# A change to a kernel

A Trainium2 kernel in raw Bass. Each change is traced through the code before it is run; then its result is given, and at the end why.

## The inputs

From the reference program:

~~~python
kernel_name = 'mk_cond_resid_d2_seqx_r8_9a8d7d'
~~~

The reference program's inputs, by name, type and shape:

~~~text
x: float32 [128, 32, 256]
itok_Bx257_0_4111: int32 [128, 257]
itok_B_37_3939: int32 [128]
itok_B_0_7: int32 [128]
fside_8xS_0: float32 [8, 32]
L0_cond_Wq: float32 [256, 256]
L0_cond_Wk: float32 [128, 256]
L0_cond_Wv: float32 [128, 256]
L0_cond_Wo: float32 [256, 256]
L0_cond_q_norm_scale: float32 [32]
L0_cond_k_norm_scale: float32 [32]
L0_cond_k_blocks: float32 [4112, 4, 16, 32]
L0_cond_v_blocks: float32 [4112, 4, 16, 32]
L1_cond_weights: float32 [8, 32, 32]
~~~

## The kernel

This version passes the check below. Parts that the changes do not touch are left out, as marked.

~~~python
from contextlib import ExitStack
import concourse.bass as bass
from concourse import mybir
ALU = mybir.AluOpType
ACT = mybir.ActivationFunctionType
AX = mybir.AxisListType.X
F32 = mybir.dt.float32
BF16 = mybir.dt.bfloat16
I32 = mybir.dt.int32
I16 = mybir.dt.int16
P = 128
B, T, D = 128, 32, 256
G, M, HD = 4, 2, 32
HALF = HD // 2
GH = G * HD
BLOCK = 16
NBLK = 257
CBLK = 16 * NBLK
WINDOW = 128
TILES = B * T // P
SEEN_AT = 7
K_SCATTERS, Q_SCATTERS = 14, 5
BT = P // T
ROW = 2 * GH
PAIR = 2
NR = 80
WIN = PAIR * NR
NSUB = 8
NW = 3
JW = WINDOW // BLOCK + 3
RB = BLOCK // PAIR
RING = 8
LAG = 1
GT = 4
NGRP = TILES // GT
SCALE = float(D) ** -0.5
EPS = 1e-6
BIG = 2.0 ** 100
MISS = 131072.0
MAGIC = 12582912.0
INV2PI = 0.15915494309189535
TWO_PI = (6.28125, 0.00193500518798828125, 3.019915981956753e-07)
HALF_PI = 1.5707963267948966
PI_IN = 3.1415925
CONST_COLS = [("iota", NBLK), ("upos", WIN), ("inv", HALF), ("jwin", JW), ("tcol", 1), ("batch", 1), ("oprow", RB), ("eps", 1),
              ("ident", P), ("dmask", T), ("blk1", P), ("bdm", BT), ("earlier", 5 * P)]
CO = {}
NCONST = 0
# ... lines 49 to 51 left out
def attention_kernel(nc, xT, x, table, p0, p0T, subj, wkvT, wqT, woT, qs, ks, cache, wsub, consts, sel4, out):
    blk_dram = nc.dram_tensor("block_scratch", [B, JW], F32, kind="Internal").ap()
    ws_dram = nc.dram_tensor("subject_scratch", [B, HD * (HD + 1)], F32, kind="Internal").ap()
    merged = nc.dram_tensor("merged_blocks", [B * NW * BLOCK, ROW], F32, kind="Internal").ap()
    mask_dram = nc.dram_tensor("mask_scratch", [TILES, T, BT, WIN], BF16, kind="Internal").ap()
    with ExitStack() as ctx:
        def sb(name, shape, dt=F32):
            return ctx.enter_context(nc.sbuf_tensor(name, shape, dt))
        def sem(name):
            return ctx.enter_context(nc.semaphore(name))
        bank = [ctx.enter_context(nc.psum_tensor(f"bank{i}", [P, 512], F32)) for i in range(8)]
        cst = sb("cst", [P, NCONST])
        sel4_sb = sb("sel4_sb", [BT, P])
        wkv = sb("wkv", [P, 2, 2 * GH])
        wq = sb("wq", [P, 2, 2 * GH])
# ... lines 67 to 95 left out
        gidx = sb("gidx", [NR, 2, B], I32)
        gcur = [sb(f"gcur{i}", [NR, 2, BT], I32) for i in range(2)]
        dabs = sb("dabs", [P, NW, BLOCK])
        sel16 = sb("sel16", [P, BLOCK])
        dst_bt = sb("dst_bt", [P, T])
        sidx = sb("sidx", [P, TILES], I32)
        subj_i = sb("subj_i", [P, 1], I32)
        small_i = sb("small_i", [BT, 2, TILES], I32)
        small = sb("small", [BT, 2, TILES])
        pos = sb("pos", [P, TILES])
        par = sb("par", [P, TILES])
# ... lines 107 to 114 left out
        ccss = {w: (sb(f"cc_{w}", [P, TILES, HD]), sb(f"ss_{w}", [P, TILES, HD])) for w in "kq"}
        mask = [sb(f"mask{i}", [P, BT, WIN], BF16) for i in range(2)]
        wsg = sb("wsg", [P, TILES, HD + 1])
        sq = sb("sq", [P, 2, GT * 2 * GH])
# ... lines 119 to 128 left out
        blk_st = [nrm_rb[:, :, :, :].rearrange("p a k n -> p (a k n)"),
                  kv_all[:, :, :, :, :].rearrange("p r a b c -> p (r a b c)")]
        qbd = [sb(f"qbd{i}", [P, BT, M, P]) for i in range(2)]
        tflat = trig[:, :, :, :].rearrange("p a t d -> p (a t d)")
        kT, sm, pr = ([tflat[:, (2 * a + i) * 2 * WIN:(2 * a + i + 1) * 2 * WIN].rearrange("p (m w) -> p m w", m=2)
                       for i in range(2)] for a in range(3))
        nmax = [sb(f"nmax{i}", [P, M]) for i in range(2)]
        pT = [sb(f"pT{i}", [P, PAIR, M, P]) for i in range(2)]
        rsum = [sb(f"rsum{i}", [P, BT * M]) for i in range(2)]
        rinv = sb("rinv", [P, BT * M])
        rdiag = rb[:, 0, 0:256].rearrange("p (a t) -> p a t", t=T)
        oT = rb[:, 0, 256:512].rearrange("p (m b t) -> p m b t", m=M, b=BT)
        rbc = rb[:, 0, 512:768].rearrange("p (a t) -> p a t", t=T)
        xin = [a[:, 0:D] for a in (tab, junk)]
        x1 = [nrm[:, i, 0:D] for i in range(2)]
        ob = [nrm[:, i, D:2 * D] for i in range(2)]
        wbd = [sb(f"wbd{i}", [P, BT, HD]) for i in range(2)]
        def c(name):
            return cst[:, CO[name][0]:CO[name][1]]
        ident = c("ident")
        cst_in = sem("cst_in")
# ... lines 150 to 198 left out
        old_in = [sem(f"old_in{i}") for i in range(RING)]
        win_in = [sem(f"win_in{i}") for i in range(RING)]
        gcur_done = sem("gcur_done")
        pool_passed = sem("pool_passed")
        dve_passed = sem("dve_passed")
        kt_ps = sem("kt_ps")
        kt_done = sem("kt_done")
        s_done = sem("s_done")
        sm_done = sem("sm_done")
        exp_done = sem("exp_done")
        pt_ps = sem("pt_ps")
        pt_done = sem("pt_done")
        pv_done = sem("pv_done")
        rinv_done = sem("rinv_done")
# ... lines 213 to 226 left out
        proj_bank = [(bank[a], bank[a + 1]) for a in (0, 2, 6)]
        def alone(eng, sem_):
            eng.sem_inc(sem_, 1)
        def sizes(cnt):
            heads = G if cnt < NGRP else 2 * G
            return cnt % 2, "k" if cnt < NGRP else "q", heads, GT * heads * HD, cnt % NGRP
        def rope_a(eng, cnt):
            k, w, heads, n, grp = sizes(cnt)
            eng.wait_ge(nrm_done, cnt + 1)
            if cnt >= 2:
                eng.wait_ge(rope_done, cnt - 1)
            a = nrm[:, k, 0:n].rearrange("p (t h d) -> p t h d", t=GT, h=heads)
            cc = ccss[w][0][:, grp * GT:(grp + 1) * GT, :].rearrange("p t (o d) -> p t o d", o=1)\
                .broadcast_to([P, GT, heads, HD])
            eng.tensor_tensor(ra[:, k, 0:n].rearrange("p (t h d) -> p t h d", t=GT, h=heads), a, cc, ALU.mult)\
                .then_inc(ra_done, 1)
        def runs(emit):
            def driver(eng):
                emit(0, True, False)
                with eng.Fori(1, B // 8 - 1) as it:
                    emit(it, False, False)
                emit(B // 8 - 1, False, True)
            return driver
        @block.sync
        def _(sp):
# ... lines 252 to 255 left out
            def load_xt(grp):
                sp.dma_start(qT[:, grp * GT:(grp + 1) * GT, :, :], xT[:, grp * GT:(grp + 1) * GT, :, :]).then_inc(xt_in[grp], 16)
# ... lines 258 to 268 left out
            sp.wait_ge(ws_stored, 16)
            for q in range(BT):
                sp.dma_start(wsg[q * HD:(q + 1) * HD, :, :],
                             ws_dram.rearrange("(i q) (c e) -> q c i e", q=BT, c=HD)[q]).then_inc(ws_in, 16)
            sp.wait_ge(blk_out[0], 16)
            for grp in range(6, NGRP):
                load_xt(grp)
            sp.wait_ge(mask_out, 16 * BT)
            def load_mask(tile, k):
                for g in range(G):
                    sp.dma_start(mask[k][g * T:(g + 1) * T, :, :].rearrange("t q w -> t (q w)"),
                                 mask_dram[bass.ds(tile, 1), :, :, :].rearrange("i t q w -> (i t) (q w)"))\
                        .then_inc(mask_in[k], 16)
            def load_x(tile, k):
                sp.dma_start(xin[k][:, :], x[bass.ts(tile, P), :]).then_inc(x_in[k], 16)
            def step(it, first, last_):
                for k in range(2):
                    tile = it * 2 + k
                    if not last_:
                        sp.wait_ge(sm_done, tile * 4 + 4)
                        load_mask(tile + 2, k)
                        sp.wait_ge(x1_done, tile + 1)
                        load_x(tile + 2, k)
                    sp.wait_ge(ob_done, tile + 1)
                    sp.dma_start(out[bass.ts(tile, P), :], ob[k][:, :]).then_inc(o_out[k], 16)
# ... lines 294 to 300 left out
        def _(pool):
# ... lines 302 to 309 left out
            def fetch_blocks(i, w):
                pool.indirect_dma_start(blk_st[i], None, cache.rearrange("(r a) c -> r (a c)", a=BLOCK),
                                        bass.IndirectOffsetOnAxis(ap=blk_i[:, w:w + 1], axis=0),
                                        bounds_check=CBLK - 1, oob_is_err=False).then_inc(blk_in[i], 16)
            def store_blocks(i, w):
                pool.wait_ge(blk_in[i], 16)
                pool.dma_start(merged.rearrange("(b w o) c -> b w (o c)", w=NW, o=BLOCK)[:, w, :], blk_st[i])\
                    .then_inc(blk_out[w], 16)
# ... lines 318 to 322 left out
            def tables(w, sc_):
                cc, ss = ccss[w]
                lo_b, hi_b = (sc_[:, h * HALF:(h + 1) * HALF].rearrange("p (o d) -> p o d", o=1)
                              .broadcast_to([P, TILES, HALF]) for h in range(2))
                pool.tensor_tensor(cc[:, :, 0:HALF], cs[:, :, :], lo_b, ALU.mult)
                pool.tensor_tensor(cc[:, :, HALF:HD], cs[:, :, :], hi_b, ALU.mult)
                pool.tensor_tensor(ss[:, :, 0:HALF], minus_sn[:, :, :], hi_b, ALU.mult)
                pool.tensor_tensor(ss[:, :, HALF:HD], sn[:, :, :], lo_b, ALU.mult).then_inc(rope_rdy, 1)
# ... lines 331 to 336 left out
            def scatter(i):
                if i % GT == 0:
                    pool.wait_ge(rope_done, i // GT + 1)
                    pool.wait_ge(vcopy, 2 * (i // GT) + 2)
                pool.indirect_dma_start(merged, bass.IndirectOffsetOnAxis(ap=sidx[:, i:i + 1], axis=0), kvn[:, i, :], None,
                                        bounds_check=B * NW * BLOCK - 1, oob_is_err=False).then_inc(scat, 16)
# ... lines 343 to 353 left out
            def gather_old(index, k):
                pool.indirect_dma_start(kv[k][0:NR, :, :, :].rearrange("p a b c -> p (a b c)"), None,
                                        cache.rearrange("(r a) c -> r (a c)", a=PAIR),
                                        bass.IndirectOffsetOnAxis(ap=index, axis=0),
                                        bounds_check=CBLK * RB - 1, oob_is_err=False).then_inc(old_in[k], 16)
            def gather_new(index, k):
                pool.indirect_dma_start(kv[k][0:NR, :, :, :].rearrange("p a b c -> p (a b c)"), None,
                                        merged.rearrange("(r a) c -> r (a c)", a=PAIR),
                                        bass.IndirectOffsetOnAxis(ap=index, axis=0),
                                        bounds_check=B * NW * RB - 1, oob_is_err=False).then_inc(win_in[k], 16)
            pool.wait_ge(gidx_rdy, 1)
            pool.wait_ge(zeroed, 8)
# ... lines 366 to 368 left out
            for n in range(RING - LAG):
                pool.wait_ge(old_in[n], 16)
                gather_new(gidx[:, 1, n:n + 1], n)
                if n + 4 < RING:
                    gather_old(gidx[:, 0, n + 4:n + 5], n + 4)
            def step(it, first, last_):
                for k in range(2):
                    tile = it * 2 + k
                    if not last_:
                        pool.wait_ge(gcur_done, tile + 1)
                    for j in range(4):
                        if not last_:
                            pool.wait_ge(pv_done, tile * 4 + (j + 1))
                            alone(pool, pool_passed)
                            gather_old(gcur[k][:, 0, j:j + 1], 4 * k + j)
                        if last_ and (k == 1 or j >= LAG):
                            continue
                        kn, jn = (k, j - LAG) if j >= LAG else (1 - k, j + 4 - LAG)
                        pool.wait_ge(old_in[4 * kn + jn], 16 * (it + (1 if kn > k else 2)))
                        alone(pool, pool_passed)
                        gather_new(gidx[:, 1, 4 + jn:5 + jn] if first and kn > k else gcur[kn][:, 1, jn:jn + 1], 4 * kn + jn)
            runs(step)(pool)
        @block.scalar
        def _(act):
# ... lines 393 to 400 left out
            NLOW = WINDOW // PAIR
            def masks(tiles):
                for i in tiles:
                    nc.scalar.activation(mrow[:, i, :, 0:NLOW], u2[:, :, 0:NLOW], ACT.Relu, bias=lo[:, i:i + 1], scale=-BIG)
                    nc.scalar.activation(mrow[:, i, :, NLOW:NR], u2[:, :, NLOW:NR], ACT.Relu, bias=hi[:, i:i + 1], scale=BIG)\
                        .then_inc(mrow_rdy, 1)
            def store_masks():
                act.wait_ge(mrow_rdy, TILES)
                for q in range(BT):
                    act.dma_start(mask_dram[:, :, q, :].rearrange("i t w -> t i w"),
                                  mrow[q * T:(q + 1) * T, :, :, :].rearrange("p i e n -> p i (e n)")).then_inc(mask_out, 16)
# ... lines 412 to 419 left out
            def root(grp_cnt, k, n):
                act.wait_ge(ss_done, grp_cnt + 1)
                nc.scalar.activation(rms[:, k, 0:n], ssum[:, k, 0:n], ACT.Sqrt, bias=c("eps"), scale=1.0 / HD)\
                    .then_inc(rms_done, 1)
            def squares(cnt):
                k = cnt % 2
                for h in range(2):
# ... lines 427 to 433 left out
                    if cnt < NGRP:
                        nc.scalar.activation(sq[:, k, h * 2 * GH:(h + 1) * 2 * GH].rearrange("p (t n) -> p t n", t=2),
                                             src[:, :, 0:GH], ACT.Square).then_inc(sq_done, 1)
                        nc.scalar.activation(kvn[:, slice(cnt * GT + 2 * h, cnt * GT + 2 * h + 2), GH:ROW], src[:, :, GH:2 * GH], ACT.Copy)\
                            .then_inc(vcopy, 1)
                    else:
                        nc.scalar.activation(sq[:, k, h * 4 * GH:(h + 1) * 4 * GH], ps[:, :], ACT.Square)\
                            .then_inc(sq_done, 1)
            def evac(grp):
                for h in range(2):
                    act.wait_ge(qt_ps, 2 * grp + h + 1)
                    nc.scalar.activation(qT[:, slice(grp * GT + 2 * h, grp * GT + 2 * h + 2), :, :].rearrange("p t m q -> p (t m q)"),
                                         bank[4 + h][:, :], ACT.Copy).then_inc(qt_done, 1)
            def clear_kv(i):
                act.wait_ge(blk_out[1], 16)
                act.wait_ge(blk_out[2], 16)
                zero = c("iota")[64:P, 0:1].broadcast_to([P - 64, RING // 4 * PAIR * ROW])
                nc.scalar.activation(kv_all[64:P, i * RING // 4:(i + 1) * RING // 4, :, :, :].rearrange("p r a b c -> p (r a b c)"),
                                     zero, ACT.Copy).then_inc(zeroed, 1)
# ... lines 453 to 455 left out
            for cnt in range(2 * NGRP):
# ... lines 457 to 462 left out
                if 8 <= cnt < 12:
                    clear_kv(cnt - 8)
                root(cnt, cnt % 2, GT * G if cnt < NGRP else GT * 2 * G)
                if cnt >= NGRP + 3:
                    evac(cnt - NGRP - 3)
            for grp in range(NGRP - 3, NGRP):
                evac(grp)
            def kt_evac(m, k):
                act.wait_ge(kt_ps, m + 1)
                nc.scalar.activation(kT[k][:, :, :].rearrange("p b (e n) -> p (b e) n", e=PAIR),
                                     bank[4][:, :].rearrange("p (b n) -> p b n", b=4)[:, :, 0:NR],
                                     ACT.Copy).then_inc(kt_done, 1)
            def make_qbd(tile, k, g):
                nc.scalar.activation(qbd[k][g * HD:(g + 1) * HD, :, :, g * T:(g + 1) * T],
                                     qT[g * HD:(g + 1) * HD, bass.ds(tile, 1), :, :].rearrange(
                                         "p o m (q t) -> p (o q) m t", q=BT), ACT.Copy, scale=-1.0).then_inc(qbd_done, 1)
            act.wait_ge(zeroed, 8)
            act.wait_ge(qt_done, NB1)
            for g in range(G):
                make_qbd(0, 0, g)
            kt_evac(0, 0)
            def step(it, first, last_):
                for j in range(8):
                    n = it * 8 + j
                    b2 = j % 2
                    act.wait_ge(sm_done, n + 1)
                    if not (first and j < 2):
                        act.wait_ge(pt_ps, n - 1)
                    if j % 4 == 0 and not first:
                        act.wait_ge(rinv_done, it * 2 + (j // 4 - 1))
                    for m in range(M):
                        col = (j % 4) * M + m
                        ins = nc.scalar.activation(pr[b2][:, m, :], sm[b2][:, m, :], ACT.Exp,
                                                   bias=nmax[b2][:, m:m + 1], scale=-1.0,
                                                   accum_out=rsum[j // 4][:, col:col + 1])
                    ins.then_inc(exp_done, 1)
                    if j % 2 == 0 and not (last_ and j == 6):
                        if not (first and j == 0):
                            act.wait_ge(s_done, n)
                        kt_evac(it * 4 + (j // 2 + 1), (j // 2 + 1) % 2)
                    if not (last_ and j >= 4):
                        if j % 4 == 0 and not (first and j == 0):
                            act.wait_ge(s_done, n)
                        for g in ((0,), (1, 2), (3,), ())[j % 4]:
                            make_qbd(it * 2 + (j // 4 + 1), (j // 4 + 1) % 2, g)
            runs(step)(act)
        @block.vector
        def _(dve):
            n_chain = [0]
            def link(ins):
                n_chain[0] += 1
                ins.then_inc(chain, 1)
                dve.wait_ge(chain, n_chain[0])
            V = nc.vector
# ... lines 517 to 549 left out
            def reduced(dest, shift):
                link(V.tensor_scalar(kk[:, :, :], ang[:, :, :], INV2PI, shift / (2 * 3.141592653589793), ALU.mult, ALU.add))
                link(V.tensor_scalar(kk[:, :, :], kk[:, :, :], MAGIC, None, ALU.add))
                link(V.tensor_scalar(kk[:, :, :], kk[:, :, :], MAGIC, None, ALU.subtract))
                link(V.scalar_tensor_tensor(dest[:, :, :], kk[:, :, :], -TWO_PI[0], ang[:, :, :], ALU.mult, ALU.add))
                link(V.scalar_tensor_tensor(dest[:, :, :], kk[:, :, :], -TWO_PI[1], dest[:, :, :], ALU.mult, ALU.add))
                link(V.scalar_tensor_tensor(dest[:, :, :], kk[:, :, :], -TWO_PI[2], dest[:, :, :], ALU.mult, ALU.add))
# ... lines 557 to 579 left out
            for w in range(NW):
                ins = V.tensor_scalar(seen[:, w, :, :], wrow[:, :, :].rearrange("p b j -> p j b"),
                                      blkw[:, JW - NW + w:JW - NW + w + 1], None, ALU.is_equal)
            ins.then_inc(seen_rdy, 1)
            dve.wait_ge(lost_ps, 1)
            V.tensor_scalar(final[:, :], bank[5][:, 0:NW * (BLOCK + 1)].rearrange("p (w o) -> p w o", w=NW)[:, :, BLOCK], 0.0,
                            None, ALU.is_equal)
            link(V.tensor_scalar(lost[:, :, :].rearrange("p w o -> p (w o)"), bank[5][:, 0:NW * (BLOCK + 1)], 0.0, MISS,
                                 ALU.is_gt, ALU.mult))
            V.tensor_copy(names[:, :, 0], final[:, :])
            V.tensor_scalar(names[:, :, 1], final[:, :], c("batch"), None, ALU.mult)
            link(V.tensor_tensor(names[:, :, 2], final[:, :], c("iota")[:, 0:NW], ALU.mult))
            dve.sem_inc(names_rdy, 1)
            dve.wait_ge(found_ps, 1)
            link(V.tensor_copy(found[:, :, :].rearrange("p j a -> p (j a)"), bank[4][:, 128:128 + 3 * JW]))
            link(V.scalar_tensor_tensor(entry[:, :], found[:, :, 1], float(NW), found[:, :, 2], ALU.mult, ALU.add))
            V.tensor_scalar(first_row[:, 0, 0:NW], entry[:, JW - NW:JW], float(BLOCK), None, ALU.mult)
            link(V.tensor_tensor(dabs[:, :, :], lost[:, :, 0:BLOCK],
                                 c("iota")[:, 0:BLOCK].rearrange("p (w o) -> p w o", w=1).broadcast_to([P, NW, BLOCK]), ALU.add))
            link(V.tensor_tensor(dabs[:, :, :], dabs[:, :, :],
                                 first_row[:, 0, 0:NW].rearrange("p (w o) -> p w o", o=1).broadcast_to([P, NW, BLOCK]), ALU.add))
            da = dabs[:, :, :].rearrange("p w o -> p (w o)")
            link(V.tensor_scalar(dst_bt[:, :], da[:, 0:T], sel16[:, 0:1], None, ALU.mult))
            for v in range(1, BLOCK):
                ins = V.scalar_tensor_tensor(dst_bt[:, :], da[:, v:v + T], sel16[:, v:v + 1], dst_bt[:, :], ALU.mult, ALU.add)
                if v < BLOCK - 1:
                    link(ins)
            ins.then_inc(dst_rdy, 1)
            def gather_rows():
                V.tensor_scalar(first_row[:, 0, :], found[:, :, 0], MISS, None, ALU.mult)
                link(V.tensor_scalar(first_row[:, 1, :], found[:, :, 0], -MISS, MISS, ALU.mult, ALU.add))
                for s_, at in enumerate((blkw, entry)):
                    ins = V.scalar_tensor_tensor(first_row[:, s_, :], at[:, :], float(RB), first_row[:, s_, :], ALU.mult, ALU.add)
                link(ins)
                o_b = c("oprow").rearrange("p (o r) -> p o r", o=1).broadcast_to([P, JW, RB])
                for s_ in range(2):
                    ins = V.tensor_tensor(rows88[:, s_, :].rearrange("p (j o) -> p j o", j=JW),
                                          first_row[:, s_, :].rearrange("p (j o) -> p j o", o=1).broadcast_to([P, JW, RB]),
                                          o_b, ALU.add)
                link(ins)
                link(V.tensor_scalar(rows[:, :, :], rows88[:, :, 0:NR], sel9[:, 0:1], None, ALU.mult))
                for v in range(1, RB + 1):
                    ins = V.scalar_tensor_tensor(rows[:, :, :], rows88[:, :, v:v + NR], sel9[:, v:v + 1], rows[:, :, :],
                                                 ALU.mult, ALU.add)
                    if v < RB:
                        link(ins)
                ins.then_inc(rows_rdy, 1)
            def sums(cnt):
                k, _, heads, n, grp = sizes(cnt)
                dve.wait_ge(sq_done, 2 * cnt + 2)
                V.tensor_reduce(ssum[:, k, 0:GT * heads], sq[:, k, 0:n].rearrange("p (a d) -> p a d", d=HD), AX, ALU.add)\
                    .then_inc(ss_done, 1)
            def invert(cnt):
                k, _, heads, _, _ = sizes(cnt)
                dve.wait_ge(rms_done, cnt + 1)
                V.reciprocal(rin[:, k, 0:GT * heads], rms[:, k, 0:GT * heads]).then_inc(rin_done, 1)
            def norm(cnt):
                k, _, heads, n, grp = sizes(cnt)
                dve.wait_ge(rin_done, cnt + 1)
                for h in range(2):
                    src = proj_bank[cnt % 3][h][:, :].rearrange("p (t a d) -> p t a d", t=2, d=HD)[:, :, 0:heads, :]
                    rv = rin[:, k, h * 2 * heads:(h + 1) * 2 * heads].rearrange("p (t a o) -> p t a o", t=2, o=1)\
                        .broadcast_to([P, 2, heads, HD])
                    ins = V.tensor_tensor(nrm[:, k, h * n // 2:(h + 1) * n // 2].rearrange("p (t a d) -> p t a d", t=2, d=HD),
                                          src, rv, ALU.mult)
                ins.then_inc(nrm_done, 1)
            def rope_b(cnt):
                k, w, heads, n, grp = sizes(cnt)
                if grp == 0:
                    dve.wait_ge(rope_rdy, 1 + cnt // NGRP)
                dve.wait_ge(nrm_done, cnt + 1)
                v4 = nrm[:, k, 0:n].rearrange("p (t a d) -> p t a d", t=GT, d=HD)
                o4 = rb[:, k, 0:n].rearrange("p (t a d) -> p t a d", t=GT, d=HD)
                ss = ccss[w][1][:, grp * GT:(grp + 1) * GT, :].rearrange("p t (o d) -> p t o d", o=1)
                for h in range(2):
                    ins = V.tensor_tensor(o4[:, :, :, h * HALF:(h + 1) * HALF], v4[:, :, :, (1 - h) * HALF:(2 - h) * HALF],
                                          ss[:, :, :, h * HALF:(h + 1) * HALF].broadcast_to([P, GT, heads, HALF]), ALU.mult)
                ins.then_inc(rb_done, 1)
            def roped(cnt):
                k, _, heads, n, grp = sizes(cnt)
                dve.wait_ge(rb_done, cnt + 1)
                dve.wait_ge(ra_done, cnt + 1)
                if cnt < NGRP:
                    dest = kvn[:, grp * GT:(grp + 1) * GT, 0:GH]
                else:
                    if grp >= 2:
                        dve.wait_ge(qt_ps, 2 * grp - 2)
                    dest = qr[:, k, :, :, :].rearrange("p t m q -> p t (m q)")
                V.tensor_tensor(dest, ra[:, k, 0:n].rearrange("p (t n) -> p t n", t=GT),
                                rb[:, k, 0:n].rearrange("p (t n) -> p t n", t=GT), ALU.add).then_inc(rope_done, 1)
            dve.wait_ge(blk_out[0], 16)
            sums(0)
            for cnt in range(2 * NGRP):
                invert(cnt)
                if cnt + 1 < 2 * NGRP:
                    sums(cnt + 1)
                norm(cnt)
                if cnt >= 1:
                    roped(cnt - 1)
                if cnt == 0:
                    dve.wait_ge(ws_stored, 16)
                rope_b(cnt)
                if cnt < NGRP:
                    rope_a(dve, cnt)
                if cnt == 0:
                    dve.wait_ge(dst_ps, 1)
                    V.tensor_copy(sidx[:, :], bank[5][:, 128:128 + TILES]).then_inc(sidx_rdy, 1)
                elif cnt == 4:
                    gather_rows()
                elif cnt == 8:
                    dve.wait_ge(rows_ps, 1)
                    V.tensor_copy(gidx[:, :, :].rearrange("p s b -> p (s b)"), bank[4][0:NR, 0:2 * B]).then_inc(gidx_rdy, 1)
            roped(2 * NGRP - 1)
            def pt_evac(n, k, free):
                dve.wait_ge(pt_ps, n + 1)
                if free is not None:
                    dve.wait_ge(pv_done, free)
                V.tensor_copy(pT[k][0:NR, :, :, :].rearrange("p e m q -> p (e m q)"), bank[2 + k][0:NR, :])\
                    .then_inc(pt_done, 1)
            def diag(tile, k):
                dve.wait_ge(exp_done, tile * 4 + 4)
                V.reciprocal(rinv[:, :], rsum[k][:, :]).then_inc(rinv_done, 1)
                dve.wait_ge(rinv_done, tile + 1)
                V.tensor_tensor(rdiag[:, :, :], c("dmask").rearrange("p (o t) -> p o t", o=1).broadcast_to([P, BT * M, T]),
                                rinv[:, :].rearrange("p (n o) -> p n o", o=1).broadcast_to([P, BT * M, T]), ALU.mult)\
                    .then_inc(rdiag_done, 1)
            def rbc_copy(tile):
                dve.wait_ge(pv_done, tile * 4 + 4)
                dve.wait_ge(r_done, tile + 1)
                V.tensor_copy(rbc[:, :, :].rearrange("p a t -> p (a t)"), bank[5][:, 256:512]).then_inc(rbc_done, 1)
            def normed(tile, k, wait_wo):
                rbc_copy(tile)
                dve.wait_ge(rbc_done, tile + 1)
                if wait_wo:
                    dve.wait_ge(wo_done, tile)
                V.tensor_tensor(oT[:, :, :, :].rearrange("p m b t -> p b m t"),
                                bank[5][:, 0:256].rearrange("p (b m t) -> p b m t", b=BT, m=M),
                                rbc[:, :, :].rearrange("p (b m) t -> p b m t", b=BT), ALU.mult).then_inc(on_done, 1)
            def residual(tile, k, it2):
                dve.wait_ge(wo_done, tile + 1)
                dve.wait_ge(x_in[k], it2)
                V.tensor_tensor(x1[k][:, :], bank[6][:, 0:D], xin[k][:, :], ALU.add).then_inc(x1_done, 1)
            def result(tile, k, stored):
                dve.wait_ge(l1_done, tile + 1)
                if stored is not None:
                    dve.wait_ge(o_out[k], stored)
                V.scalar_tensor_tensor(ob[k][:, :], bank[7][:, 0:D], wsg[:, bass.ds(tile, 1), HD:HD + 1].rearrange("p o d -> p (o d)"),
                                       x1[k][:, :], ALU.add, ALU.add).then_inc(ob_done, 1)
            def step(it, first, last_):
                for j in range(8):
                    n = it * 8 + j
                    b2 = j % 2
                    if j % 4 == 0:
                        dve.wait_ge(mask_in[j // 4], it * 64 + 64)
                    dve.wait_ge(s_done, n + 1)
                    if not (first and j < 2):
                        dve.wait_ge(exp_done, n - 1)
                    alone(dve, dve_passed)
                    for m in range(M):
                        ins = V.tensor_tensor_reduce(out=sm[b2][:, m, :], in0=bank[b2][:, m * WIN:(m + 1) * WIN],
                                                     in1=mask[j // 4][:, j % 4, :],
                                                     scale=SCALE, scalar=3.0e38, op0=ALU.add, op1=ALU.min,
                                                     accum_out=nmax[b2][:, m:m + 1])
                    ins.then_inc(sm_done, 1)
                    if j % 4 == 1 and not last_:
                        V.tensor_copy(gcur[j // 4][:, :, :], gidx[:, :, bass.ds(it * 8 + (4 * (j // 4) + RING), 4)])\
                            .then_inc(gcur_done, 1)
                    tl = it * 2 + (j // 4 - 1)
                    tk = (j // 4 + 1) % 2
                    tail = not (first and j < 4)
                    if j % 4 == 0 and tail:
                        diag(tl, tk)
                        make_wbd(tl, tk, not (isinstance(it, int) and tl <= 1))
                    if not (first and j == 0):
                        pt_evac(n - 1, (j - 1) % 2, None if first and j <= 2 else n - 2)
                    if not tail or j % 4 == 0:
                        continue
                    if j % 4 == 1:
                        normed(tl, tk, not (first and j < 8 and j // 4 == 1))
                    elif j % 4 == 2:
                        residual(tl, tk, 16 * (it + 1) if j > 4 else 16 * it)
                    else:
                        result(tl, tk, None if first else (16 * it if j > 4 else 16 * (it - 1)) if not isinstance(it, int)
                               else max(0, 16 * it if j > 4 else 16 * (it - 1)) or None)
            def make_wbd(tile, k, used):
                if used:
                    dve.wait_ge(l1_done, tile - 1)
                w = wsg[:, bass.ds(tile, 1), 0:HD].broadcast_to([P, BT, HD])
                m = c("bdm").rearrange("p (q o) -> p q o", o=1).broadcast_to([P, BT, HD])
                V.tensor_tensor(wbd[k][:, :, :], w, m, ALU.mult).then_inc(wbd_done, 1)
            dve.wait_ge(zeroed, 8)
            dve.wait_ge(ws_in, 16 * BT)
            step(0, True, False)
            step(1, False, False)
            with dve.Fori(2, B // 8 - 1) as it:
                step(it, False, False)
            step(B // 8 - 1, False, True)
            tl = TILES - 1
            diag(tl, 1)
            pt_evac(B - 1, 1, B - 2)
            make_wbd(tl, 1, True)
            normed(tl, 1, True)
            residual(tl, 1, 16 * (TILES // 2))
            result(tl, 1, 16 * (TILES // 2 - 1))
        @block.tensor
        def _(pe):
            mm = nc.tensor.matmul
            pe.wait_ge(small_rdy, 1)
            mm(bank[4][:, 0:2 * TILES], sel4_sb[:, :], small[:, :, :].rearrange("q a i -> q (a i)"),
               start=True, stop=True).then_inc(small_ps, 1)
            pe.wait_ge(w_in, 80)
            def project(cnt):
                w = wkv if cnt < NGRP else wq
                pe.wait_ge(xt_in[cnt % NGRP], 16)
                if cnt >= 3:
                    pe.wait_ge(nrm_done, cnt - 2)
                    pe.wait_ge(vcopy, 2 * min(cnt - 2, NGRP))
                    pe.wait_ge(sq_done, 2 * (cnt - 2))
                for h in range(2):
                    for t2 in range(2):
                        for c_ in range(2):
                            ins = mm(proj_bank[cnt % 3][h][:, t2 * 2 * GH:(t2 + 1) * 2 * GH],
                                     qT[:, cnt % NGRP * GT + 2 * h + t2, c_, :], w[:, c_, :],
                                     start=(c_ == 0), stop=(c_ == 1))
                    ins.then_inc(proj_done, 1)
            def q_transposes(grp, k):
                pe.wait_ge(rope_done, NGRP + grp + 1)
                for h in range(2):
                    if grp >= 1:
                        pe.wait_ge(qt_done, 2 * grp - 1 + h)
                    for t2 in range(2):
                        for m in range(M):
                            ins = nc.tensor.transpose(bank[4 + h][:, (t2 * M + m) * P:(t2 * M + m + 1) * P],
                                                      qr[:, k, 2 * h + t2, m, :], ident)
                    ins.then_inc(qt_ps, 1)
            for cnt in range(2):
                project(cnt)
            pe.wait_ge(same_rdy, 1)
            for w in range(NW):
                for w2 in range(NW):
                    ins = mm(bank[5][:, w * (BLOCK + 1):(w + 1) * (BLOCK + 1)], same[:, w2, w, :], cover[:, w2, :],
                             start=(w2 == 0), stop=(w2 == NW - 1))
            ins.then_inc(lost_ps, 1)
            pe.wait_ge(names_rdy, 1)
            pe.wait_ge(seen_rdy, 1)
            for j in range(JW):
                for w2 in range(NW):
                    ins = mm(bank[4][:, 128 + 3 * j:131 + 3 * j], seen[:, w2, j, :], names[:, w2, :],
                             start=(w2 == 0), stop=(w2 == NW - 1))
            ins.then_inc(found_ps, 1)
            pe.wait_ge(dst_rdy, 1)
            for q in range(BT):
                ins = mm(bank[5][q * T:(q + 1) * T, 128:128 + TILES], dst_bt[:, :],
                         ident.rearrange("p (i q) -> p q i", q=BT)[:, q, :], start=True, stop=True)
            ins.then_inc(dst_ps, 1)
            for cnt in range(2, 2 * NGRP):
                project(cnt)
                if cnt == NGRP - 1:
                    pe.wait_ge(rows_rdy, 1)
                    for s_ in range(2):
                        ins = nc.tensor.transpose(bank[4][0:NR, s_ * B:(s_ + 1) * B], rows[:, s_, :], ident)
                    ins.then_inc(rows_ps, 1)
                if cnt >= NGRP + 3:
                    q_transposes(cnt - NGRP - 3, (cnt - 3) % 2)
            for grp in range(NGRP - 3, NGRP):
                q_transposes(grp, grp % 2)
            def keys_t(slots, m, landed, free):
                if free is not None:
                    pe.wait_ge(kt_done, free)
                for i, s in enumerate(slots):
                    pe.wait_ge(win_in[s], landed)
                    for e in range(PAIR):
                        ins = nc.tensor.transpose(bank[4][:, (i * PAIR + e) * P:(i * PAIR + e + 1) * P],
                                                  kv[s][:, e, 0, :], ident)
                ins.then_inc(kt_ps, 1)
            def scores(j, n, tile, free):
                pe.wait_ge(kt_done, n_pair(n, j))
                pe.wait_ge(qbd_done, tile * G + G)
                if free is not None:
                    pe.wait_ge(sm_done, free)
                for m in range(M):
                    ins = mm(bank[j % 2][:, m * WIN:(m + 1) * WIN], qbd[(j // 4) % 2][:, j % 4, m, :],
                             kT[(j // 2) % 2][:, j % 2, :], start=True, stop=True)
                ins.then_inc(s_done, 1)
            def n_pair(n, j):
                return n_pairs[0] + (j // 2 + 1)
            n_pairs = [0]
            def pv(j, free):
                k = j % 2
                if free is not None:
                    pe.wait_ge(on_done, free)
                for e in range(PAIR):
                    for g in range(G):
                        ins = mm(bank[5][g * HD:(g + 1) * HD, (j % 4) * 64:(j % 4) * 64 + 64],
                                 kv[j][:, e, 1, g * HD:(g + 1) * HD], pT[k][:, e, :, g * T:(g + 1) * T],
                                 start=(e == 0), stop=(e == PAIR - 1))
                ins.then_inc(pv_done, 1)
            def recips(tile, free):
                pe.wait_ge(rdiag_done, tile + 1)
                if free:
                    pe.wait_ge(on_done, tile)
                mm(bank[5][:, 256:512], c("blk1"), rdiag[:, :, :].rearrange("p a t -> p (a t)"),
                   start=True, stop=True).then_inc(r_done, 1)
            def out_proj(tile, free):
                pe.wait_ge(on_done, tile + 1)
                if free:
                    pe.wait_ge(x1_done, tile)
                for m in range(M):
                    ins = mm(bank[6][:, 0:D], oT[:, m, :, :].rearrange("p b t -> p (b t)"), wo[:, m, :],
                             start=(m == 0), stop=(m == M - 1))
                ins.then_inc(wo_done, 1)
            def subject(tile, k, free):
                pe.wait_ge(x1_done, tile + 1)
                pe.wait_ge(wbd_done, tile + 1)
                if free:
                    pe.wait_ge(ob_done, tile)
                mm(bank[7][:, 0:D], wbd[k][:, :, :].rearrange("p a b -> p (a b)"), x1[k][:, :],
                   start=True, stop=True).then_inc(l1_done, 1)
            pe.wait_ge(qt_done, NB1)
            pe.wait_ge(zeroed, 8)
            keys_t((0, 1), 0, 16, None)
            n_pairs[0] = 0
            scores(0, 0, 0, None)
            def step(it, first, last_):
                for j in range(8):
                    n = it * 8 + j
                    if j % 2 == 0 and not (last_ and j == 6):
                        m = it * 4 + (j // 2 + 1)
                        nx = 16 * (it + 1) if j < 6 else 16 * (it + 2)
                        keys_t(((j + 2) % 8, (j + 3) % 8), m, nx, m)
                    if not (last_ and j == 7):
                        n_pairs[0] = it * 4 if j < 7 else it * 4 + 4
                        scores((j + 1) % 8, n + 1, it * 2 + (j + 1) // 4, None if first and j < 1 else n)
                    pe.wait_ge(exp_done, n + 1)
                    if not (first and j < 2):
                        pe.wait_ge(pt_done, n - 1)
                    for e in range(PAIR):
                        for m in range(M):
                            ins = nc.tensor.transpose(bank[2 + j % 2][0:NR, (e * M + m) * P:(e * M + m + 1) * P],
                                                      pr[j % 2][:, m, e * NR:(e + 1) * NR], ident)
                    ins.then_inc(pt_ps, 1)
                    tl = it * 2 + (j // 4 - 1)
                    tk = (j // 4 + 1) % 2
                    tail = not (first and j < 4)
                    if tail and j % 4 == 0:
                        recips(tl, not (first and j == 4))
                    if not (first and j == 0):
                        pe.wait_ge(pt_done, n)
                        pv((j - 1) % 8, tl + 1 if tail and j % 4 == 1 else None)
                    if tail and j % 4 == 1:
                        out_proj(tl, not (first and j == 5))
                    if tail and j % 4 == 2:
                        subject(tl, tk, not (first and j == 6))
            runs(step)(pe)
            tl = TILES - 1
            recips(tl, True)
            pe.wait_ge(pt_done, B)
            pv(7, None)
            out_proj(tl, True)
            subject(tl, 1, True)
def host_constants():
    import numpy as np
    v = {}
    p = np.arange(P)
    v["iota"] = np.tile(np.arange(NBLK), (P, 1))
    v["upos"] = np.tile((np.arange(PAIR)[:, None] + PAIR * np.arange(NR)[None, :]).ravel(), (P, 1))
    freq = np.float32(1) / np.power(np.float32(10000), np.arange(HALF, dtype=np.float32) / np.float32(HALF))
    v["inv"] = np.tile(freq, (P, 1))
    v["jwin"] = np.tile(np.arange(JW) - WINDOW // BLOCK, (P, 1))
    v["tcol"] = (p % T)[:, None]
    v["batch"] = p[:, None]
    v["oprow"] = np.tile(np.arange(RB), (P, 1))
    v["eps"] = np.full((P, 1), EPS)
    v["ident"] = np.eye(P)
    v["dmask"] = (p % T)[:, None] == np.arange(T)[None, :]
    v["blk1"] = (p // T)[:, None] == (p // HD)[None, :]
    v["bdm"] = (p // T)[:, None] == np.arange(BT)[None, :]
    v["earlier"] = np.concatenate([p[None, :] <= p[:, None]] * 2 + [p[None, :] < p[:, None]] * 3, axis=1)
    consts = np.concatenate([np.asarray(v[n], np.float32) for n, _ in CONST_COLS], axis=1)
    sel4 = (np.arange(BT)[:, None] == (p // T)[None, :]).astype(np.float32)
    return np.ascontiguousarray(consts), sel4
def kernel(x, itok_Bx257_0_4111, itok_B_37_3939, itok_B_0_7, fside_8xS_0, L0_cond_Wq, L0_cond_Wk, L0_cond_Wv,
           L0_cond_Wo, L0_cond_q_norm_scale, L0_cond_k_norm_scale, L0_cond_k_blocks, L0_cond_v_blocks,
           L1_cond_weights):
    import numpy as np
    import concourse.bacc as bacc
    from concourse.bass_utils import run_bass_kernel_spmd as run
    a = np.asarray
    xf = a(x).reshape(B * T, D)
    kb = a(L0_cond_k_blocks).transpose(0, 2, 1, 3).reshape(CBLK, BLOCK, GH)
    vb = a(L0_cond_v_blocks).transpose(0, 2, 1, 3).reshape(CBLK, BLOCK, GH)
    cache = np.concatenate([kb, vb], axis=2).reshape(CBLK * BLOCK, ROW)
    wq = a(L0_cond_Wq).reshape(G, M, HD, D).transpose(1, 0, 2, 3).reshape(M * GH, D).T
    wkv = np.concatenate([a(L0_cond_Wk), a(L0_cond_Wv)], axis=0).T
    wo = a(L0_cond_Wo).reshape(D, G, M, HD).transpose(2, 1, 3, 0).reshape(M * GH, D)
    wsub = np.concatenate([a(L1_cond_weights), a(fside_8xS_0)[:, :, None]], axis=2).reshape(NSUB, HD * (HD + 1))
    consts, sel4 = host_constants()
    ins = {
        "xT": xf.reshape(TILES, P, 2, P).transpose(3, 0, 2, 1), "x": xf, "table": a(itok_Bx257_0_4111), "p0": a(itok_B_37_3939),
        "p0T": a(itok_B_37_3939).reshape(TILES, BT).T, "subj": a(itok_B_0_7),
        "wkvT": wkv, "wqT": wq, "woT": wo, "qs": a(L0_cond_q_norm_scale), "ks": a(L0_cond_k_norm_scale),
        "cache": cache, "wsub": wsub, "consts": consts, "sel4": sel4,
    }
    nc = bacc.Bacc("TRN2", target_bir_lowering=False, num_devices=1)
    arrays, args = {}, []
    for name, v in ins.items():
        v = np.ascontiguousarray(v)
        arrays[f"in_{name}"] = v
        args.append(nc.dram_tensor(f"in_{name}", v.shape, mybir.dt.from_np(v.dtype), kind="ExternalInput").ap())
    out = nc.dram_tensor("out", (B * T, D), F32, kind="ExternalOutput").ap()
    attention_kernel(nc, *args, out)
    r = run(nc, [arrays], core_ids=[0])
    return r.results[0]["out"].reshape(B, T, D)
~~~

## The check

Each version is built for the chip and then run in the instruction-level simulator with its race detector on. The run must end, and the outputs must be finite and agree with the reference within bounds. A version can fail by a data race, a semaphore race, a deadlock, NaN or inf, wrong values, a read of memory that it has not written, or a refusal by the build. The simulator fills memory that was never written with NaN and refuses most reads of bytes that still belong to an earlier tile.

## Change 1, to the kernel above

~~~diff
--- before.py
+++ after.py
@@ -742,6 +742,9 @@
                                                      accum_out=nmax[b2][:, m:m + 1])
                     ins.then_inc(sm_done, 1)
                     if j % 4 == 1 and not last_:
+                        for q in range(BT):
+                            dve.wait_ge(win_in[j - 1 + q], 16 * (it + 1))
+                        alone(dve, dve_passed)
                         V.tensor_copy(gcur[j // 4][:, :, :], gidx[:, :, bass.ds(it * 8 + (4 * (j // 4) + RING), 4)])\
                             .then_inc(gcur_done, 1)
                     tl = it * 2 + (j // 4 - 1)
@@ -843,7 +846,7 @@
                     q_transposes(cnt - NGRP - 3, (cnt - 3) % 2)
             for grp in range(NGRP - 3, NGRP):
                 q_transposes(grp, grp % 2)
-            def keys_t(slots, m, landed, free):
+            def keys_t(slots, landed, free):
                 if free is not None:
                     pe.wait_ge(kt_done, free)
                 for i, s in enumerate(slots):
@@ -852,8 +855,8 @@
                         ins = nc.tensor.transpose(bank[4][:, (i * PAIR + e) * P:(i * PAIR + e + 1) * P],
                                                   kv[s][:, e, 0, :], ident)
                 ins.then_inc(kt_ps, 1)
-            def scores(j, n, tile, free):
-                pe.wait_ge(kt_done, n_pair(n, j))
+            def scores(j, n, pair, tile, free):
+                pe.wait_ge(kt_done, pair + 1)
                 pe.wait_ge(qbd_done, tile * G + G)
                 if free is not None:
                     pe.wait_ge(sm_done, free)
@@ -861,11 +864,9 @@
                     ins = mm(bank[j % 2][:, m * WIN:(m + 1) * WIN], qbd[(j // 4) % 2][:, j % 4, m, :],
                              kT[(j // 2) % 2][:, j % 2, :], start=True, stop=True)
                 ins.then_inc(s_done, 1)
-            def n_pair(n, j):
-                return n_pairs[0] + (j // 2 + 1)
-            n_pairs = [0]
-            def pv(j, free):
+            def pv(n, j, free):
                 k = j % 2
+                pe.wait_ge(pt_done, n)
                 if free is not None:
                     pe.wait_ge(on_done, free)
                 for e in range(PAIR):
@@ -897,19 +898,18 @@
                    start=True, stop=True).then_inc(l1_done, 1)
             pe.wait_ge(qt_done, NB1)
             pe.wait_ge(zeroed, 8)
-            keys_t((0, 1), 0, 16, None)
-            n_pairs[0] = 0
-            scores(0, 0, 0, None)
+            keys_t((0, 1), 16, None)
+            scores(0, 0, 0, 0, None)
             def step(it, first, last_):
                 for j in range(8):
                     n = it * 8 + j
-                    if j % 2 == 0 and not (last_ and j == 6):
-                        m = it * 4 + (j // 2 + 1)
-                        nx = 16 * (it + 1) if j < 6 else 16 * (it + 2)
-                        keys_t(((j + 2) % 8, (j + 3) % 8), m, nx, m)
+                    tl = it * 2 + (j // 4 - 1)
+                    tk = (j // 4 + 1) % 2
+                    tail = not (first and j < 4)
+                    if j % 4 != 1 and not (first and j == 0):
+                        pv(n, (j - 1) % 8, None)
                     if not (last_ and j == 7):
-                        n_pairs[0] = it * 4 if j < 7 else it * 4 + 4
-                        scores((j + 1) % 8, n + 1, it * 2 + (j + 1) // 4, None if first and j < 1 else n)
+                        scores((j + 1) % 8, n + 1, it * 4 + (j + 1) // 2, it * 2 + (j + 1) // 4, None if first and j < 1 else n)
                     pe.wait_ge(exp_done, n + 1)
                     if not (first and j < 2):
                         pe.wait_ge(pt_done, n - 1)
@@ -918,14 +918,12 @@
                             ins = nc.tensor.transpose(bank[2 + j % 2][0:NR, (e * M + m) * P:(e * M + m + 1) * P],
                                                       pr[j % 2][:, m, e * NR:(e + 1) * NR], ident)
                     ins.then_inc(pt_ps, 1)
-                    tl = it * 2 + (j // 4 - 1)
-                    tk = (j // 4 + 1) % 2
-                    tail = not (first and j < 4)
+                    if j % 2 == 0 and not (last_ and j == 6):
+                        keys_t(((j + 2) % 8, (j + 3) % 8), 16 * (it + 1) if j < 6 else 16 * (it + 2), it * 4 + (j // 2 + 1))
                     if tail and j % 4 == 0:
                         recips(tl, not (first and j == 4))
-                    if not (first and j == 0):
-                        pe.wait_ge(pt_done, n)
-                        pv((j - 1) % 8, tl + 1 if tail and j % 4 == 1 else None)
+                    if j % 4 == 1:
+                        pv(n, (j - 1) % 8, tl + 1 if tail else None)
                     if tail and j % 4 == 1:
                         out_proj(tl, not (first and j == 5))
                     if tail and j % 4 == 2:
@@ -933,8 +931,7 @@
             runs(step)(pe)
             tl = TILES - 1
             recips(tl, True)
-            pe.wait_ge(pt_done, B)
-            pv(7, None)
+            pv(B, 7, None)
             out_proj(tl, True)
             subject(tl, 1, True)
 def host_constants():
~~~

### Trace

1. The diff in order.
- DVE `step`: at `j % 4 == 1` and not last, four waits `win_in[j - 1 + q] >= 16 * (it + 1)` and an `alone(dve, dve_passed)` go before the `gcur` copy.
- `keys_t` loses its unused `m`; `scores` takes `pair` and waits `kt_done >= pair + 1`; `n_pair` and `n_pairs` go.
- `pv` takes `n` and holds `pt_done >= n` itself.
- PE `step`: `pv` moves ahead of `scores` except at `j % 4 == 1`; `keys_t` (bank 4) moves from the head of the step to after the probability transposes; `tl`, `tk`, `tail` are computed earlier.
- Tail: `pv(B, 7, None)`.

2. Arguments. The old call was `keys_t(slots, m, nx, m)`, so `free` was m = it*4 + j//2 + 1. The new third argument is the same, and `landed` is the old `nx`. For `scores` the old threshold was it*4 + (j+1)//2 + 1 for j < 7, and it*4 + 4 + 1 at j = 7. New: `it * 4 + (j + 1) // 2` plus 1, giving 4it+5 at j = 7. Equal everywhere. The first call has pair 0 and threshold 1, met by `kt_evac(0, 0)`. No name stays stale: both `pv` calls in the step pass n, and the tail passes B = 128, the old threshold.

3. Does `scores` still find its kT? At j = 0, it = 0 it needs pair 0, done. Then `keys_t((2,3), 16, 1)` follows the transposes. ACT at j = 0 does exp 0, then `kt_evac(1, 1)` waiting `kt_ps >= 2`. PE at j = 1 issues scores 2 with `kt_done >= 2`. Middle, it = 5: j = 6 loads pair 24, j = 7 scores it with `kt_done >= 25`. Last, it = 15: j = 4 loads pair 63 (slots 6,7), j = 5 scores n = 126, j = 6 scores n = 127, j = 7 skips. ACT's evacuation follows exp n, and PE's `keys_t` follows `exp_done >= n + 1`, so neither waits on the other in a ring.

4. Can bank 4 or kT be overwritten early? `keys_t` waits `kt_done >= m`, so ACT has read pair m-1 before bank 4 is written. ACT writes kT for pair m after `s_done >= n`, with n = 2m-2; the last reader of that buffer was score 2m-3 = n-1, counted by s_done = n. Both hold under the new order.

5. What did the old place of `keys_t` order besides its own data? Pool reads `gcur[k]` as indices for `gather_old` and `gather_new`; DVE rewrites it. Formerly, `s_done >= n + 1` at DVE j = 1 covered scores n, issued after `keys_t` of slots 2,3 with its `win_in` wait. Now score 8it+1 is issued before those keys, so that chain is gone. The new waits are the question: do they cover every reader? `gcur[0]` written at trip it serves slots 0..3 of trip it+1, whose gathers raise `win_in[0..3]` to 16(it+2). At trip it+1, DVE waits precisely 16(it+2) on all four. `gather_old` is covered too, as Pool waits `old_in` before issuing the matching `gather_new`. At j = 5 the slots are 4..7, including slot 7, whose gather is issued in the next Pool trip at k = 0, j = 0. The Trainium skill says a DMA's full increment of 16 means its data has landed, and each ring slot has its own semaphore. The write-after-read is closed.

6. Can those waits deadlock? Trip 0, j = 1: slots 0..3 come from Pool's prologue `range(RING - LAG)`. Trip 0, j = 5: slot 7 needs `gcur_done >= 1` (DVE j = 1), `pv_done >= 1` (PE j = 1), `old_in[7] >= 16` (prologue, n = 3). PE's pv 0 needs `pt_done >= 1`, from DVE j = 1's `pt_evac(0)`. All precede DVE j = 5. Middle trip: slot 3 for it is gathered in Pool trip it-1 at k = 1, j = 0, needing gcur_done 2it and pv_done 8it-3, both from trip it-1. Slot 7 for it needs gcur_done 2it+1 and pv_done 8it+1; PE reaches that pv at j = 1 with slots 2,3 landed. Trip 14's copies feed trip 15; the last trip skips copy and waits.

7. Can a later increment meet DVE's wait? The next `gather_new` into slots 0..3 follows Pool's `gcur_done >= 2it + 1`, incremented by the copy after DVE's waits; slots 4..7 follow `2it + 2`, from j = 5. So the next 16 cannot be issued before the wait passed. PE's own waits stay ahead through `pv_done`.

8. Does early `pv` wait on work that needs a later PE instruction? At step n, `pt_done >= n` needs DVE `pt_evac(n-1)`: it follows sm n (`s_done >= n + 1`, issued in PE step n-1), `pt_ps >= n` (PE step n-1) and `pv_done >= n - 2` (PE step n-2). At j % 4 == 0 DVE runs `diag` first: `exp_done >= n`, already awaited by PE in step n-1; `make_wbd` waits `l1_done >= tile - 1`, older. At j % 4 == 1 `pv` waits `on_done >= tl + 1`, from `normed`, which needs `pv_done` 4tl+4 and `r_done` from PE step j = 0. There `pv` stays late, and `exp_done >= n + 1` ahead of it rests on sm n, which DVE issues earlier in that step.

9. Bank 5. At j % 4 == 0, `pv` now precedes `recips`. `rbc_copy` waits both `pv_done >= tile * 4 + 4` and `r_done`, so DVE reads only after both; the next write is `pv` at j % 4 == 1, held by `on_done >= tl + 1`. `start` clears bits per bank and quadrant, as the Trainium skill states; each `pv` runs e = 0 over four quadrants, then e = 1, and `recips` falls between whole groups. At the end `recips` precedes `pv`, again whole groups.

10. kv slots. `pv` of slot j-1 reads data whose `win_in` was awaited by `keys_t` at least two steps earlier on PE. `gather_old` waits for that `pv_done`; the keys transposes precede it, and matmuls complete in program order per the Trainium skill. Banks 0,1 keep `sm_done >= n`, banks 2,3 keep `pt_done >= n - 1`, pr keeps ACT's `pt_ps >= n - 1`.

11. Build matters: no operand, shape or allocation is new; `win_in` exists as a list of 8 and indices 0..7 are in range. The extra `sem_inc` targets `dve_passed`, which no printed line waits on. Where squares and other lines are left out, nothing is rested on them.

12. Weighing: no fault was found. The riskiest place is the rewrite of `gcur` beside Pool's index reads, since moving `keys_t` dropped its ordering; `dve.wait_ge(win_in[j - 1 + q], 16 * (it + 1))` closes it. A pass is expected.

Verdict before the run: it passes the check (chance of passing: 88 in 100).

### Result

The version passed the check.

## Why change 1 passed

A near version failed with a data race:

~~~text
RaceCondition: Single-core race (core 0)
WRITE(gcur0) without proper synchronization with prior op READ(gcur0) that updates old_in3 to 32, but this WRITE only waited on old_in3 >= 16.
Prior Instruction I-453 :  PL DMACopy out=[dt.float32@kv_all_set+1536:[[4096, 80], [1, 512]]] in=[dt.float32@in_cache_set:[[512, 32896], [1, 512]], dt.int32@gcur0_set+3:[[8, 80], [1, 1]], R[Pool_val_32895_451]] queue=qPoolDynamic mode=Copy oob_is_err=False cce_op=AluOpType.bypass single_packet=False ant_dge_precooked=False  update:S[old_in3]+=16
Current Instruction I-1669 : DVE TensorCopy out=[dt.int32@gcur0_set:[[8, 80], [1, 8]]] in=[dt.int32@gidx_set+16:[[256, 80], [128, 2], [1, 4]]]  update:S[gcur_done]++1
~~~

From that version to this one:

~~~diff
--- before.py
+++ after.py
@@ -743,4 +743,7 @@
                     ins.then_inc(sm_done, 1)
                     if j % 4 == 1 and not last_:
+                        for q in range(BT):
+                            dve.wait_ge(win_in[j - 1 + q], 16 * (it + 1))
+                        alone(dve, dve_passed)
                         V.tensor_copy(gcur[j // 4][:, :, :], gidx[:, :, bass.ds(it * 8 + (4 * (j // 4) + RING), 4)])\
                             .then_inc(gcur_done, 1)
~~~

The easiest break was the DVE rewrite of `gcur[j // 4]` while Pool's gathers still read their indices from it. This version holds it back with `dve.wait_ge(win_in[j - 1 + q], 16 * (it + 1))` for four slots.

The near version lacks only the three added lines. Its message names both accesses. The read is the `gather_old` at `gcur0_set+3`, which raises `old_in3` to 32. The write is the copy from `gidx_set+16`; `it * 8 + RING` is 16, so `it` is 1. There the write had waited only on `old_in3 >= 16`.

With the lines, DVE at trip 1 waits for `win_in[3] >= 32`. The `gather_new` that brings it to 32 is issued only after Pool waits `old_in[3] >= 16 * (it + 2)`, which is 32 at Pool's trip 0. The read has therefore finished before the write.

In the original kernel `keys_t` of slots 2 and 3 stood before `scores` of n = 8it+1, so DVE's `s_done` wait carried their landing. The change moved `keys_t` behind that score.

The deciding rule comes from the message: the write must be ordered after the full count of the DMA that reads its indices from the buffer, here through Pool's `old_in` wait. The Trainium skill agrees that only a DMA's full increment shows its data landed. The chip is not run.

The trace in hindsight. Step 5 decided it: it saw that moving `keys_t` removed the ordering, counted 16(it+2) on the four slots, and reached `gather_old` through Pool's `old_in` wait, the very read in the message. Steps 6 and 7 rightly cleared the new waits of deadlock and of early refilling. The pass settles for the simulator the early `pv`, the bank 5 order and the new DVE waits. Step 6 leans on left-out lines: the `gather_old` of slots 0 to 3 that Pool's prologue waits for is not printed, and the change does not touch it.

To carry over. When a PE key load moves behind a score, check whether another engine relied on that score's semaphore to know that the gathers had finished reading their index buffer, and count the replacement wait for every slot.
